# A change to a kernel

A Trainium2 kernel in Tile for eight cores. Each change is traced through the code before it is run; then its result is given, and at the end why.

## The inputs

From the reference program:

~~~python
kernel_name = 'mk_xattn_ffn_d1_seqx_r2_16bc8c'
~~~

The reference program's inputs, by name, type and shape, before any split over the cores:

~~~text
x: bfloat16 [4, 1024, 1024]
ctx_2048: bfloat16 [4, 1024, 1024]
L0_ffn_pweight: bfloat16 [1024, 1024, 4]
L0_ffn_nweight: bfloat16 [1024, 1024, 4]
L0_ffn_exps: bfloat16 [4]
L0_ffn_bexps: bfloat16 [4]
L0_ffn_mask_weight: bfloat16 [4]
L0_ffn_scale: bfloat16 [1]
L0_ffn_pbias: bfloat16 [1024, 4]
L0_ffn_nbias: bfloat16 [1024, 4]
L0_ffn_biasscale: bfloat16 [1]
~~~

## The kernel

This version passes the check below.

~~~python
from concourse import bass, mybir
from concourse.libnrt import CoreAddress, get_dma_mask_from_physical, logical_to_physical_core_id
BF = mybir.dt.bfloat16
F32 = mybir.dt.float32
ACT = mybir.ActivationFunctionType
ALU = mybir.AluOpType
ENG = mybir.EngineType
PSUM = bass.MemoryType.PSUM
EPS = 1e-5
MAGIC = 12582912.0
BIG = 1e30
L_MIN, L_MAX = 1e-18, 1e18
NJ = 4
NHP = 8
def input_shard_spec():
    batch = (("core_a", "core_b"), None, None)
    rows = (("core_a", "core_b", "hbm"), None, None)
    return {
        "x": batch,
        "ctx_2048": batch,
        "L0_ffn_pweight": rows,
        "L0_ffn_nweight": rows,
    }
def blocks_of(J):
    return [(2 * J + 1, 64, 64), (2 * J, 0, 128)] + [(t, 0, 128) for t in range(2 * J)]
def units_of(J):
    bl = blocks_of(J)
    if J == 0:
        return [[(hp, bl), (hp + 1, bl)] for hp in range(0, NHP, 2)]
    if J == 1:
        return [[(hp, bl)] for hp in range(NHP)]
    if J == 2:
        out = []
        for hp in range(0, NHP, 2):
            out += [[(hp, bl[:4])], [(hp, bl[4:]), (hp + 1, bl[:2])], [(hp + 1, bl[2:])]]
        return out
    return [u for hp in range(NHP) for u in ([(hp, bl[:4])], [(hp, bl[4:])])]
TUNE = {}
JORD = (0, 1, 2, 3)
DVE_MASK = (1, 2, 3)
class Plan:
    def __init__(self, rings, tune, lat=0.13, slack=0.1):
        self.tasks, self.of, self.marks, self.tune = [], {}, {}, tune
        self.rings = {k: [n, []] for k, n in rings.items()}
        self.lat, self.slack = lat, slack
    def add(self, key, eng, dur, fn, deps=(), takes=(), frees=(), marks=(), alts=None):
        if alts:
            eng = self.tune.get(("eng",) + key, eng)
            dur, run = alts[eng], fn
            fn = lambda: run(self.of[key]["eng"])
        kind = key if isinstance(key, str) or key[0] == "w" else key[:2]
        t = dict(key=key, eng=eng, dur=dur, fn=fn, deps=list(deps), takes=list(takes), frees=list(frees),
                 kind=kind, alts=alts, bias=self.tune.get(kind, 0.0))
        self.tasks.append(t)
        self.of[key] = t
        self.marks[key] = (key, dur)
        for k, off in marks:
            self.marks[k] = (key, off)
    def order(self):
        users = {t["key"]: [] for t in self.tasks}
        for t in self.tasks:
            for d in t["deps"]:
                users[self.marks[d][0]].append(t["key"])
        rank = {}
        def path(k):
            if k not in rank:
                rank[k] = 0.0
                rank[k] = self.of[k]["dur"] + max([self.lat + path(u) for u in users[k]], default=0.0)
            return rank[k]
        for t in self.tasks:
            path(t["key"])
        start, free, released, held = {}, {}, {}, {}
        out = []
        def ring_at(name, more):
            n, log = self.rings[name]
            i = len(log) + more - n
            return 0.0 if i < 0 else released.get((name, log[i]) if i < len(log) else None)
        def after_deps(t):
            at = 0.0
            for d in t["deps"]:
                k, off = self.marks[d]
                at = max(at, start[k] + off + (0.0 if self.of[k]["eng"] == t["eng"] else self.lat))
            return at
        def rings_for(t, at):
            picks, more = [], {}
            for names, label in t["takes"]:
                best = None
                for nm in names:
                    r = ring_at(nm, more.get(nm, 0))
                    if r is not None and (best is None or r < best[0] - 1e-9 and best[0] > at):
                        best = (r, nm)
                if best is None:
                    return None
                at = max(at, best[0])
                picks.append((best[1], label))
                more[best[1]] = more.get(best[1], 0) + 1
            return at, picks
        waits = {t["key"]: len(t["deps"]) for t in self.tasks}
        avail = [(t, 0.0) for t in self.tasks if not t["deps"]]
        while avail:
            per = {}
            for n, (t, at) in enumerate(avail):
                r = rings_for(t, at) if t["takes"] else (at, ())
                if r is not None:
                    a = max(r[0], free.get(t["eng"], 0.0))
                    per.setdefault(t["eng"], []).append((a, n, r[1], rank[t["key"]] + t["bias"]))
            assert per, [t["key"] for t, _ in avail]
            best = None
            for c in per.values():
                t0 = min(q[0] for q in c) + self.slack
                q = max((q for q in c if q[0] <= t0), key=lambda q: q[3])
                if best is None or q[0] < best[0]:
                    best = q
            a, n, picks, _ = best
            t = avail.pop(n)[0]
            for nm, label in picks:
                self.rings[nm][1].append(label)
                held[label] = nm
            start[t["key"]] = a
            free[t["eng"]] = a + t["dur"]
            for label in t["frees"]:
                released[held[label], label] = a + t["dur"] + self.lat
            out.append((a, t))
            for u in users[t["key"]]:
                waits[u] -= 1
                if not waits[u]:
                    avail.append((self.of[u], after_deps(self.of[u])))
        assert len(out) == len(self.tasks)
        self.held = held
        return out
def kernel(tc, ins, outs):
    nc = tc.nc
    x_d, ctx_d = ins["x"], ins["ctx_2048"]
    p_d, n_d = ins["L0_ffn_pweight"], ins["L0_ffn_nweight"]
    out_d = outs[0]
    group = [list(range(8))]
    par = nc.sync.partition_id() % 2
    gpar = nc.gpsimd.partition_id() % 2
    with (
        tc.sbuf_pool(name="keep", bufs=1) as keep,
        tc.sbuf_pool(name="stage", bufs=5) as stage,
        tc.sbuf_pool(name="work", bufs=2) as work,
        tc.sbuf_pool(name="small", bufs=4) as small,
        tc.tile_pool(name="ps_s", bufs=3, space=PSUM) as ps_s,
        tc.tile_pool(name="ps_o", bufs=1, space=PSUM) as ps_o,
        tc.tile_pool(name="ps_m", bufs=1, space=PSUM) as ps_m,
    ):
        ctx = [stage.tile([128, 1024], BF, name="ctx") for _ in range(8)]
        x = keep.tile([128, NJ, 1024], BF, name="x")
        v = keep.tile([128, 8, 16, 66], BF, name="v")
        kT = keep.tile([128, NHP, 1024], BF, name="kT")
        qT = keep.tile([128, NJ, NHP, 128], BF, name="qT")
        pn = keep.tile([128, 2, 4096], BF, name="pn")
        th = pn
        wsh = keep.tile([128, 8, 128], BF, name="wsh")
        wall = [keep.tile([128, 8, 4, 128], BF, name="wall%d" % g) for g in range(2)]
        pts = [keep.tile([128, 2, 1024], BF, name="pt%d" % i) for i in range(4)]
        pts0 = [keep.tile([128, 2, 256], BF, name="pz%d" % i) for i in range(NHP)]
        x1 = keep.tile([128, NJ, 1024], BF, name="x1")
        ev = [keep.tile([128, 2, 7, 512], BF, name="ev%d" % J) for J in range(NJ)]
        bias_b = keep.tile([128, 1024], BF, name="bias_b")
        inv = keep.tile([128, NJ, 16], F32, name="inv")
        safe = keep.tile([128, 8], BF, name="safe")
        safes = keep.tile([128, 8, 8], BF, name="safes")
        n_safe = keep.tile([128, 1], mybir.dt.int32, name="n_safe")
        x_rows = x_d[0].rearrange("(J p c) d -> c J p d", p=128, c=2)
        def load_x(J):
            nc.sync.dma_start(out=x[:, J, :], in_=x_rows[bass.ds(par, 1), J].rearrange("c p d -> p (c d)"))
        def load_ctx(t):
            nc.sync.dma_start(out=ctx[t][:], in_=ctx_d[0][128 * t : 128 * t + 128, :])
        def load_w(i, h):
            src = (p_d, n_d)[i].rearrange("o i n -> o (i n)")
            nc.sync.dma_start(out=pn[:, i, 2048 * h : 2048 * h + 2048], in_=src[:, 2048 * h : 2048 * h + 2048])
        def small_load(name, n):
            t = keep.tile([128, n], BF, name=name.lower())
            nc.scalar.dma_start(out=t[:], in_=ins["L0_ffn_" + name][:].unsqueeze(0).to_broadcast([128, n]))
            return t
        exps, bexps = small_load("exps", 4), small_load("bexps", 4)
        maskw = small_load("mask_weight", 4)
        scale, bscale = small_load("scale", 1), small_load("biasscale", 1)
        pb = keep.tile([128, 8, 4], BF, name="pb")
        nb = keep.tile([128, 8, 4], BF, name="nb")
        nc.scalar.dma_start(out=pb[:], in_=ins["L0_ffn_pbias"].rearrange("(p j) n -> p j n", j=8))
        nc.scalar.dma_start(out=nb[:], in_=ins["L0_ffn_nbias"].rearrange("(p j) n -> p j n", j=8))
        ident = keep.tile([128, 128], BF, name="ident")
        both = keep.tile([128, 2, 128], BF, name="both")
        step = keep.tile([128, 128], BF, name="step")
        eye2 = keep.tile([128, 2, 64], BF, name="eye2")
        past2 = keep.tile([128, 2, 64], BF, name="past2")
        past = keep.tile([128, 64], BF, name="past")
        mhalf = keep.tile([128, 1], F32, name="mhalf")
        ones = keep.tile([128, 128], BF, name="ones")
        warm = keep.tile([128, 1], F32, name="warm")
        def constants():
            nc.vector.memset(ident[:], 0.0)
            nc.vector.memset(both[:], 0.0)
            nc.vector.memset(mhalf[:], -0.5)
            nc.vector.memset(v[:, :, :, 64:66], 1.0)
            for pt in pts0 + pts:
                nc.vector.memset(pt[:, :, 0:64], 0.0)
            nc.vector.memset(ones[:], 1.0)
            nc.vector.memset(past2[:], 1.0)
            nc.scalar.activation(warm[:], mhalf[:], ACT.Exp)
            nc.gpsimd.affine_select(
                ident[:], ident[:], pattern=[[-1, 128]], compare_op=ALU.not_equal, fill=1.0, base=0,
                channel_multiplier=1,
            )
            for c in range(2):
                for h in range(2):
                    nc.gpsimd.affine_select(
                        both[64 * h : 64 * h + 64, c, :], both[64 * h : 64 * h + 64, c, :], pattern=[[-1, 128]],
                        compare_op=ALU.is_ge, fill=-BIG, base=c, channel_multiplier=2,
                    )
            for blk in range(2):
                nc.gpsimd.tensor_copy(eye2[0:64, blk, :], ident[0:64, 0:64])
                nc.gpsimd.tensor_copy(eye2[64:128, blk, :], ident[64:128, 64:128])
        def past_mask():
            for c in range(2):
                nc.gpsimd.affine_select(
                    past2[:, c, :], past2[:, c, :], pattern=[[2, 64]], compare_op=ALU.is_ge, fill=0.0, base=c,
                    channel_multiplier=-1,
                )
            nc.gpsimd.tensor_copy(past[:], past2[:, bass.ds(gpar, 1), :].rearrange("p c f -> p (c f)"))
        def mask_past(J, hp):
            d = pt_of[J, hp][:, :, 64:192].rearrange("p e (b j) -> p e b j", b=2)
            nc.vector.tensor_tensor(
                d, d, past[:].unsqueeze(1).unsqueeze(1).to_broadcast([128, 2, 2, 64]), op=ALU.mult
            )
        def parity_mask():
            nc.gpsimd.tensor_copy(step[:], both[:, bass.ds(gpar, 1), :].rearrange("p c f -> p (c f)"))
        def ln_stats(src):
            st = small.tile([128, 2, 6], F32, name="st")
            for k in range(2):
                nc.vector.bn_stats(st[:, k, :], src[:, 512 * k : 512 * k + 512])
            return ln_aggr(st)
        def ln_aggr(st):
            mv = small.tile([128, 2], F32, name="mv")
            nc.vector.bn_aggr(mv[:], st[:])
            return mv
        def ln_rs(mv):
            rs = small.tile([128, 1], F32, name="rs")
            nc.gpsimd.tensor_scalar(rs[:], mv[:, 1:2], EPS, 1.0, op0=ALU.add, op1=ALU.mult)
            nc.gpsimd.tensor_tensor(rs[:], rs[:], mhalf[:], op=ALU.pow)
            return mv, rs
        def ln_apply(src, dst, mv, rs):
            nc.vector.tensor_scalar(dst, src, mv[:, 0:1], rs[:], op0=ALU.subtract, op1=ALU.mult)
        def bank(key, dtype, n):
            pool, name = {"m": (ps_m, "misc"), "s": (ps_s, "s"), "o": (ps_o, "po")}[plan.held[key]]
            return pool.tile([128, n], dtype, name=name)
        live = {}
        def turn(key, src):
            live[key] = bank(key, BF, 1024)
            for i in range(8):
                nc.tensor.transpose(live[key][:, 128 * i : 128 * i + 128], src[:, 128 * i : 128 * i + 128], ident[:])
        def turned(key, dst, eng="DVE"):
            (nc.vector.tensor_copy if eng == "DVE" else nc.scalar.copy)(
                dst, live[key][:].rearrange("p (i f) -> p i f", i=8)
            )
        def copy_v(t, eng):
            dst, src = v[:, t, :, 0:64], ctx[t][:].rearrange("p (h d) -> p h d", d=64)
            if eng is nc.scalar:
                nc.scalar.copy(dst, src)
            else:
                eng.tensor_copy(dst, src)
        xn, xst = {}, {}
        def stats_x(J):
            xst[J] = ln_stats(x[:, J, :])
        def norm_x(J):
            xn[J] = work.tile([128, 1024], BF, name="xn")
            ln_apply(x[:, J, :], xn[J][:], *xst[J])
        pt_of, at_of, cols_of, po_of, exps_due = {}, {}, {}, {}, {}
        n_pt, at_of_hq = [0], {}
        def scores(J, unit, key):
            s = ps_s.tile([128, 2, 512], F32, name="s")
            c, due = 0, []
            for hp, blocks in unit:
                if (J, hp) not in pt_of:
                    if J:
                        pt_of[J, hp] = pts[n_pt[0] % len(pts)]
                        n_pt[0] += 1
                    else:
                        pt_of[J, hp] = pts0[hp]
                    at_of[J, hp], cols_of[J, hp] = 64, {}
                pt, at, c0 = pt_of[J, hp], at_of[J, hp], c
                mask = bool(blocks[0][1]) and J not in DVE_MASK
                if mask:
                    for e in range(2):
                        r = slice(64 * e, 64 * e + 64)
                        nc.tensor.matmul(
                            s[:, e, c : c + 128], step[r, :], eye2[r].rearrange("p b j -> p (b j)"),
                            start=c == 0, stop=False, skip_group_check=True,
                        )
                for t, q0, w in blocks:
                    for e in range(2):
                        r = slice(64 * e, 64 * e + 64)
                        nc.tensor.matmul(
                            s[:, e, c : c + w], kT[r, hp, 128 * t : 128 * t + 128], qT[r, J, hp, q0 : q0 + w],
                            start=c == 0 and not mask, stop=True, skip_group_check=True,
                        )
                    cols_of[J, hp][t] = at + (c - c0) - (128 - w)
                    c += w
                due.append((pt, at, s, c0, c))
                at_of[J, hp] = at + c - c0
            exps_due[key] = due
        def exps_of(key):
            for pt, at, s, c0, c in exps_due[key]:
                nc.scalar.activation(pt[:, :, at : at + c - c0], s[:, :, c0:c], ACT.Exp, scale=0.125)
        def values(J, hp):
            pt, cols, hq = pt_of[J, hp], cols_of[J, hp], hp // 2
            if hp % 2 == 0:
                po_of[J, hq] = ps_o.tile([128, 4, 65], F32, name="po")
            po = po_of[J, hq]
            order = list(range(2 * J + 2))
            for e in range(2):
                for i, t in enumerate(order):
                    nc.tensor.matmul(
                        po[:, 2 * (hp % 2) + e, :], pt[:, e, cols[t] : cols[t] + 128], v[:, t, 2 * hp + e, 0:65],
                        start=i == 0, stop=i == len(order) - 1,
                    )
        def attended(J, hq):
            po = po_of[J, hq]
            rl = inv[:, J, 4 * hq : 4 * hq + 4].unsqueeze(2)
            nc.vector.reciprocal(rl, po[:, :, 64:65])
            at_of_hq[J, hq] = at_sb = small.tile([128, 4, 64], BF, name="at_sb")
            nc.vector.tensor_tensor(at_sb[:], po[:, :, 0:64], rl.to_broadcast([128, 4, 64]), op=ALU.mult)
        def add_x(J, hq, eng):
            sl, at_sb = slice(256 * hq, 256 * hq + 256), at_of_hq[J, hq]
            eng.tensor_tensor(x1[:, J, sl], at_sb[:].rearrange("p h d -> p (h d)"), x[:, J, sl], op=ALU.add)
        cn = keep.tile([128, 4], F32, name="cn")
        diag = keep.tile([128, 4, 128], BF, name="diag")
        def prep_tanh():
            nc.scalar.activation(cn[:], maskw[:], ACT.Tanh, scale=0.5)
        def prep_cn():
            nc.gpsimd.tensor_scalar(cn[:], cn[:], 1.0, 0.25, op0=ALU.add, op1=ALU.mult)
            nc.gpsimd.tensor_tensor(cn[:], cn[:], exps[:], op=ALU.mult)
            nc.gpsimd.tensor_tensor(cn[:], cn[:], scale[:].to_broadcast([128, 4]), op=ALU.mult)
        def prep_diag():
            for n in range(4):
                nc.scalar.activation(diag[:, n, :], ident[:], ACT.Copy, scale=cn[:, n : n + 1])
        def tanh_w(i, q):
            sl = slice(1024 * q, 1024 * q + 1024)
            nc.scalar.activation(pn[:, i, sl], pn[:, i, sl], ACT.Tanh, scale=0.5)
        def soft_w(q, eng):
            sl = slice(1024 * q, 1024 * q + 1024)
            eng.tensor_tensor(pn[:, 0, sl], pn[:, 0, sl], pn[:, 1, sl], op=ALU.subtract)
        def build_w(g):
            wv = pn[:, 0, :].rearrange("p (i n) -> p i n", n=4)
            live["bw", g] = wp = bank(("bw", g), F32, 512)
            for k in range(4):
                ib = 4 * g + k
                for n in range(4):
                    nc.tensor.matmul(
                        wp[:, 128 * k : 128 * k + 128], wv[:, 128 * ib : 128 * ib + 128, n], diag[:, n, :],
                        start=n == 0, stop=n == 3,
                    )
        def built_w(g):
            nc.vector.tensor_copy(wsh[:, 4 * g : 4 * g + 4, :], live["bw", g][:].rearrange("p (k f) -> p k f", k=4))
        bias_t = {}
        def bias_sum():
            d = small.tile([128, 8, 4], F32, name="bd")
            nc.vector.tensor_tensor(d[:], pb[:], nb[:], op=ALU.subtract)
            nc.vector.tensor_tensor(d[:], d[:], bexps[:].unsqueeze(1).to_broadcast([128, 8, 4]), op=ALU.mult)
            r = small.tile([128, 8], F32, name="br")
            nc.vector.reduce_sum(r[:], d[:], axis=mybir.AxisListType.X)
            nc.vector.tensor_scalar(r[:], r[:], 1.0, -1.0, op0=ALU.min, op1=ALU.max)
            nc.vector.tensor_scalar(r[:], r[:], 15.0, MAGIC, op0=ALU.mult, op1=ALU.add)
            nc.vector.tensor_scalar(r[:], r[:], -MAGIC, 1.0 / 15.0, op0=ALU.add, op1=ALU.mult)
            rb = small.tile([128, 8], BF, name="brb")
            nc.vector.tensor_scalar(rb[:], r[:], bscale[:, 0:1], None, op0=ALU.mult)
            bias_t["rb"] = rb
        bias_row = nc.dram_tensor("bias_row", [1024], BF)
        def bias_put():
            nc.scalar.dma_start(out=bias_row[:].rearrange("(p j) -> p j", j=8), in_=bias_t["rb"][:])
        def bias_get():
            nc.scalar.dma_start(out=bias_b[:], in_=bias_row[:].unsqueeze(0).to_broadcast([128, 1024]))
        x1b, x2, x2T, x1cs, x1st = {}, {}, {}, {}, {}
        parts = (slice(0, 512), slice(512, 768), slice(768, 1024))
        def part_stats(J, k):
            if J not in x1cs:
                x1cs[J] = small.tile([128, 3, 6], F32, name="stx")
            nc.vector.bn_stats(x1cs[J][:, k, :], x1[:, J, parts[k]])
            if k == 2:
                x1st[J] = ln_aggr(x1cs[J])
        def ffn_bias(J):
            x1b[J] = work.tile([128, 1024], BF, name="x1b")
            nc.gpsimd.tensor_tensor(x1b[J][:], x1[:, J, :], bias_b[:], op=ALU.add)
        def ffn_norm(J):
            x2[J] = work.tile([128, 1024], BF, name="xn")
            ln_apply(x1[:, J, :], x2[J][:], *x1st[J])
        def ffn_turned(J):
            x2T[J] = work.tile([128, 8, 128], BF, name="x2T")
            turned(("T2", J), x2T[J][:])
        def chunks_of(J):
            return [(0, 4), (4, 8)] if J != JORD[-1] else [(0, 4), (4, 6), (6, 8)]
        def ffn_mm(J, h):
            live["F", J, h] = yp = bank(("F", J, h), F32, 512)
            a, b = chunks_of(J)[h]
            for ib in range(8):
                nc.tensor.matmul(
                    yp[:, 0 : 128 * (b - a)].rearrange("p (r f) -> p r f", r=b - a), x2T[J][:, ib, :],
                    wall[ib // 4][:, a:b, ib % 4, :], start=ib == 0, stop=ib == 7,
                )
        def ffn_out(J, h):
            a, b = chunks_of(J)[h]
            sl = slice(128 * a, 128 * b)
            nc.vector.tensor_tensor(x1[:, J, sl], live["F", J, h][:, 0 : 128 * (b - a)], x1b[J][:, sl], op=ALU.add)
        sems_of = {}
        for J in JORD:
            for h in range(len(chunks_of(J))):
                sems_of[J, h] = len(sems_of) + 2
        def ship(J, h):
            send(J, h, cc, cc.sems[sems_of[J, h]])
            store(J, h)
        def arrived(J, h):
            a, b = chunks_of(J)[h]
            return ev[J][:, a // 4, :, 128 * (a % 4) : 128 * (a % 4) + 128 * (b - a)]
        def send(J, h, cc, sem, entry=False):
            a, b = chunks_of(J)[h]
            for arm in tc.SwitchCoreId([ENG.Pool], n=128):
                r = arm.logical % 8
                base = arm.logical - r
                def phys(k):
                    return logical_to_physical_core_id(base + k, arm.node_id_4)
                if r == 0:
                    if entry:
                        cc.wait_entry_barrier(synchronizes=[arrived(J, h)])
                    inc = sum(get_dma_mask_from_physical(phys(k), phys(0)).bit_count() for k in range(1, 8))
                    cc.wait_inc(sem, inc, acquire=[arrived(J, h)])
                else:
                    to = CoreAddress.from_physical(phys(0))
                    cc.remote_dma(
                        arrived(J, h)[:, r - 1],
                        x1[:, J, 128 * a : 128 * b],
                        remote_sem=sem,
                        pid=to.pnc,
                        routing_id=to.rid,
                        dma_engine_mask=get_dma_mask_from_physical(phys(r), phys(0)),
                    )
        def store(J, h):
            a, b = chunks_of(J)[h]
            o = out_d.rearrange("b (J p c) d -> J p b c d", p=128, c=2)[J][:, :, :, 128 * a : 128 * b]
            two = b - a < 4
            def batch(q, b4):
                q.dma_start(out=o[:, b4], in_=arrived(J, h)[:, 2 * b4 - 1 : 2 * b4 + 1, :])
            for arm in tc.SwitchCoreId([ENG.SP], n=128):
                if arm.logical % 8 == 0:
                    nc.sync.dma_start(out=o[:, 0, 0], in_=x1[:, J, 128 * a : 128 * b])
                    nc.sync.dma_start(out=o[:, 0, 1], in_=arrived(J, h)[:, 0])
                    for b4 in (1,) if two else (1, 2, 3):
                        batch(nc.sync, b4)
            if two:
                for arm in tc.SwitchCoreId([ENG.Pool], n=128):
                    if arm.logical % 8 == 0:
                        for b4 in (2, 3):
                            batch(nc.gpsimd, b4)
        def count_safe():
            flat = inv[:].rearrange("p J h -> p (J h)")
            ge = small.tile([128, 64], F32, name="ge")
            nc.vector.tensor_scalar(ge[:], flat, 1.0 / L_MAX, None, op0=ALU.is_ge)
            le = small.tile([128, 64], F32, name="le")
            nc.vector.tensor_scalar(le[:], flat, 1.0 / L_MIN, None, op0=ALU.is_le)
            nc.vector.tensor_tensor(ge[:], ge[:], le[:], op=ALU.mult)
            one = small.tile([128, 1], F32, name="one")
            nc.vector.reduce_sum(one[:], ge[:], axis=mybir.AxisListType.X)
            nc.vector.tensor_copy(safe[:], one[:].to_broadcast([128, 8]))
        def share_safe():
            sem = cc.sems[2 + len(sems_of)]
            inc = cc.remote_dma_broadcast_einops(safes[:], safe[:], remote_sem=sem, repeat="R p i -> S p R i")
            cc.wait_inc(sem, inc, acquire=[safes[:]])
        def sum_safe():
            live["safe"] = tot = bank("safe", F32, 512)
            nc.tensor.matmul(
                tot[0:1, 0:64], ones[:, 0:1], safes[:].rearrange("p r i -> p (r i)"), start=True, stop=True
            )
        def total_safe():
            one = small.tile([128, 1], F32, name="one")
            nc.vector.reduce_sum(one[0:1, :], live["safe"][0:1, 0:64], axis=mybir.AxisListType.X)
            nc.vector.tensor_copy(n_safe[0:1, :], one[0:1, :])
        def allowed_keys():
            two = work.tile([128, 2, 512], BF, name="x1b")
            nc.gpsimd.memset(two[:], 1.0)
            for c in range(2):
                nc.gpsimd.affine_select(
                    two[:, c, 0:256], two[:, c, 0:256], pattern=[[-1, 256]], compare_op=ALU.is_ge, fill=0.0, base=c,
                    channel_multiplier=2,
                )
            m = work.tile([128, 2, 512], BF, name="xn")
            nc.gpsimd.tensor_copy(m[:, 0, 0:256], two[:, bass.ds(gpar, 1), 0:256].rearrange("p c f -> p (c f)"))
            nc.vector.tensor_scalar(m[:, 1, 0:256], m[:, 0, 0:256], 3e38, -3e38, op0=ALU.mult, op1=ALU.add)
            return m
        def exact_attention(J, m):
            nk = 256 * (J + 1)
            for h in range(16):
                hp, r = h // 2, slice(64 * (h % 2), 64 * (h % 2) + 64)
                s = ps_s.tile([128, 1024], F32, name="s")
                for k in range(0, nk, 512):
                    w = min(512, nk - k)
                    nc.tensor.matmul(s[:, k : k + w], qT[r, J, hp, :], kT[r, hp, k : k + w], start=True, stop=True)
                nc.vector.tensor_tensor(s[:, nk - 256 : nk], s[:, nk - 256 : nk], m[:, 0, 0:256], op=ALU.mult)
                nc.vector.tensor_tensor(s[:, nk - 256 : nk], s[:, nk - 256 : nk], m[:, 1, 0:256], op=ALU.add)
                top = small.tile([128, 1], F32, name="top")
                nc.vector.reduce_max(top[:], s[:, 0:nk], axis=mybir.AxisListType.X)
                nc.vector.tensor_scalar(top[:], top[:], -0.125, None, op0=ALU.mult)
                p = work.tile([128, 1024], BF, name="x1b")
                l = small.tile([128, 1], F32, name="l")
                nc.scalar.activation(p[:, 0:nk], s[:, 0:nk], ACT.Exp, bias=top[:], scale=0.125, accum_out=l[:])
                tp = ps_m.tile([128, 1024], BF, name="misc")
                for t in range(2 * J + 2):
                    nc.tensor.transpose(tp[:, 128 * t : 128 * t + 128], p[:, 128 * t : 128 * t + 128], ident[:])
                pT = work.tile([128, 8, 128], BF, name="x2T")
                nc.vector.tensor_copy(pT[:].rearrange("p t q -> p (t q)")[:, 0:nk], tp[:, 0:nk])
                po = ps_o.tile([128, 64], F32, name="po")
                for t in range(2 * J + 2):
                    nc.tensor.matmul(po[:], pT[:, t, :], v[:, t, h, 0:64], start=t == 0, stop=t == 2 * J + 1)
                nc.vector.reciprocal(l[:], l[:])
                sl = slice(64 * h, 64 * h + 64)
                nc.vector.scalar_tensor_tensor(x1[:, J, sl], po[:], l[:], x[:, J, sl], op0=ALU.mult, op1=ALU.add)
        def exact_ffn(J, cc):
            st = small.tile([128, 2, 6], F32, name="st")
            for k in range(2):
                nc.vector.bn_stats(st[:, k, :], x1[:, J, 512 * k : 512 * k + 512])
            x1st[J] = ln_rs(ln_aggr(st))
            ffn_bias(J)
            ffn_norm(J)
            plan.held.update({("T2", J): "m", ("F", J, 0): "m", ("F", J, 1): "m"})
            turn(("T2", J), x2[J][:])
            ffn_turned(J)
            for h in range(len(chunks_of(J))):
                plan.held["F", J, h] = "m"
                ffn_mm(J, h)
                ffn_out(J, h)
                send(J, h, cc, cc.sems[sems_of[J, h] - 2], entry=J == 0 and h == 0)
                store(J, h)
        def gather_w(g):
            inc = cc.remote_dma_broadcast_einops(
                wall[g][:], wsh[:, 4 * g : 4 * g + 4, :], remote_sem=cc.sems[g], repeat="R p i o -> S p R i o"
            )
            cc.wait_inc(cc.sems[g], inc, acquire=[wall[g][:]])
        rings = {"s": 3, "o": 1, "m": 1, "pt": 4, "xn": 2, "x1b": 2, "x2T": 2}
        plan = Plan(rings, TUNE, slack=TUNE.get("slack", 0.1))
        add = plan.add
        loads = [("c", 0), ("x", 0), ("c", 1), ("w", 0, 0), ("w", 1, 0), ("x", 1), ("c", 2), ("c", 3), ("w", 0, 1),
                 ("w", 1, 1), ("x", 2), ("c", 4), ("c", 5), ("x", 3), ("c", 6), ("c", 7)]
        add("power", "DMA", 2.8, lambda: None)
        for key in loads:
            deps = ["power"]
            if key[0] == "c":
                t = key[1]
                if t >= 5:
                    deps += [("cv", t - 5), ("Tc", t - 5)]
                fn = lambda t=t: load_ctx(t)
            elif key[0] == "x":
                fn = lambda J=key[1]: load_x(J)
            else:
                fn = lambda i=key[1], h=key[2]: load_w(i, h)
            add(key, "DMA", 1.46 if key[0] == "w" else 0.73, fn, deps)
        add("small", "DMA2", 9.5, lambda: None)
        add("ident", "Pool", 2.6, lambda: None)
        add("masks", "Pool", 2.6, parity_mask, ["ident"])
        add("past", "Pool", 0.7, past_mask, ["masks"])
        add("prep_tanh", "ACT", 0.1, prep_tanh, ["small"])
        add("prep_cn", "Pool", 0.6, prep_cn, ["prep_tanh"])
        add("prep_diag", "ACT", 0.8, prep_diag, ["prep_cn"])
        add("bias_sum", "DVE", 1.4, bias_sum, ["small"])
        add("bias_put", "ACT", 0.1, bias_put, ["bias_sum"])
        add("bias_get", "ACT", 0.1, bias_get, ["bias_put"])
        add("bias", "DMA3", 5.0, lambda: None, ["bias_get"])
        nc_eng = {"ACT": nc.scalar, "Pool": nc.gpsimd, "DVE": nc.vector}
        for t in range(8):
            add(("cv", t), "ACT" if t < 2 else "Pool", 0.95, lambda e, t=t: copy_v(t, nc_eng[e]), [("c", t)],
                alts={"ACT": 0.95, "Pool": 0.98, "DVE": 0.36})
            add(("Tc", t), "PE", 1.06 if t < 2 else 0.6, lambda t=t: turn(("Tc", t), ctx[t][:]), [("c", t), "ident"],
                takes=[(("m", "s"), ("Tc", t))])
            add(("Kc", t), "DVE", 0.6, lambda e, t=t: turned(("Tc", t), kT[:, :, 128 * t : 128 * t + 128], e),
                [("Tc", t)], frees=[("Tc", t)], alts={"DVE": 0.6, "ACT": 0.93})
        for J in range(NJ):
            add(("st", J), "DVE", 1.35, lambda J=J: stats_x(J), [("x", J)])
            add(("rs", J), "Pool", 0.8, lambda J=J: xst.__setitem__(J, ln_rs(xst[J])), [("st", J)])
            add(("xn", J), "DVE", 0.46, lambda J=J: norm_x(J), [("rs", J)], takes=[(("xn",), ("xn", J))])
            add(("Tx", J), "PE", 0.6 if J else 1.06, lambda J=J: turn(("Tx", J), xn[J][:]), [("xn", J), "ident"],
                takes=[(("m", "s"), ("Tx", J))], frees=[("xn", J)])
            add(("Qx", J), "DVE", 0.6, lambda e, J=J: turned(("Tx", J), qT[:, J], e), [("Tx", J)],
                frees=[("Tx", J)], alts={"DVE": 0.6, "ACT": 0.93})
        def unit_pe(u, J):
            return sum(0.066 * (len(bl) - (0.5 if bl[0][1] else 0) + (bl[0][1] > 0 and J not in DVE_MASK)) for _, bl in u)
        def unit_act(u):
            return sum(0.06 + 1.667e-3 * sum(w for _, _, w in bl) for _, bl in u)
        seen, chain = set(), []
        for n_J, J in enumerate(JORD):
            units = units_of(J)
            done = {}
            for i in range(0, len(units), 2):
                pair = units[i : i + 2]
                key = ("S", J, i)
                deps = [("Qx", J), "masks"] + [("Kc", t) for t in range(2 * J + 2)] + chain[-1:]
                takes = [(("s",), ("s", J, i + k)) for k in range(len(pair))]
                for u in pair:
                    for hp, _ in u:
                        if J and (J, hp) not in seen:
                            seen.add((J, hp))
                            takes.append((("pt",), ("pt", J, hp)))
                d = [unit_pe(u, J) for u in pair]
                add(key, "PE", sum(d) + 0.25,
                    lambda J=J, i=i, pair=pair: [scores(J, u, (J, i + k)) for k, u in enumerate(pair)],
                    deps, takes=takes, marks=[(("u", J, i), d[0] + 0.12)])
                for k, u in enumerate(pair):
                    add(("E", J, i + k), "ACT", unit_act(u), lambda J=J, n=i + k: exps_of((J, n)),
                        [key if k else ("u", J, i)] + ([("E", J, i + k - 1)] if i + k else []),
                        frees=[("s", J, i + k)])
                    for hp, bl in u:
                        done.setdefault(hp, []).append(("E", J, i + k))
                        if J in DVE_MASK and bl[0][1]:
                            add(("M", J, hp), "DVE", 0.24, lambda J=J, hp=hp: mask_past(J, hp),
                                [("E", J, i + k), "past"])
                            done[hp].append(("M", J, hp))
                chain.append(key)
            for hp in range(NHP):
                hq = hp // 2
                add(("V", J, hp), "PE", 0.066 * (2 * J + 2) + 0.05, lambda J=J, hp=hp: values(J, hp),
                    done[hp] + [("cv", t) for t in range(2 * J + 2)]
                    + ([("V", J, hp - 1)] if hp else [("V", JORD[n_J - 1], 7)] if n_J else []),
                    takes=[] if hp % 2 else [(("o",), ("o", J, hq))], frees=[("pt", J, hp)] if J else [])
                if hp % 2:
                    add(("N", J, hq), "DVE", 0.6, lambda J=J, hq=hq: attended(J, hq), [("V", J, hp)],
                        frees=[("o", J, hq)])
                    add(("A", J, hq), "DVE", 0.25, lambda e, J=J, hq=hq: add_x(J, hq, nc_eng[e]), [("N", J, hq)],
                        alts={"DVE": 0.25, "Pool": 0.7})
        for q in range(4):
            for i in range(2):
                add(("tw", i, q), "ACT", 0.9, lambda i=i, q=q: tanh_w(i, q), [("w", i, q // 2)])
            add(("sw", q), "DVE", 0.63, lambda e, q=q: soft_w(q, nc_eng[e]), [("tw", 0, q), ("tw", 1, q)],
                alts={"DVE": 0.63, "Pool": 2.2})
        for g in range(2):
            add(("bw", g), "PE", 1.15, lambda g=g: build_w(g), [("sw", 2 * g), ("sw", 2 * g + 1), "prep_diag"],
                takes=[(("m", "s"), ("bw", g))])
            add(("wc", g), "DVE", 0.6, lambda g=g: built_w(g), [("bw", g)], frees=[("bw", g)])
            add(("gi", g), "Pool", 0.2, lambda g=g: gather_w(g), [("wc", g)] + ([("gi", 0)] if g else []))
            add(("ga", g), "GATHER", 4.8, lambda: None, [("gi", g)])
        last_f, last_w = [], []
        for J in JORD:
            add(("p", J, 0), "DVE", 0.62, lambda J=J: part_stats(J, 0), [("A", J, 0), ("A", J, 1)])
            add(("p", J, 1), "DVE", 0.33, lambda J=J: part_stats(J, 1), [("A", J, 2), ("p", J, 0)])
            add(("p", J, 2), "DVE", 0.45, lambda J=J: part_stats(J, 2), [("A", J, 3), ("p", J, 1)])
            add(("rs2", J), "Pool", 0.8, lambda J=J: x1st.__setitem__(J, ln_rs(x1st[J])), [("p", J, 2)])
            add(("xb", J), "Pool", 2.15, lambda J=J: ffn_bias(J), ["bias", ("rs2", J)],
                takes=[(("x1b",), ("x1b", J))])
            add(("n2", J), "DVE", 0.46, lambda J=J: ffn_norm(J), [("rs2", J)], takes=[(("xn",), ("x2", J))])
            add(("T2", J), "PE", 0.6, lambda J=J: turn(("T2", J), x2[J][:]), [("n2", J)],
                takes=[(("m", "s"), ("T2", J))], frees=[("x2", J)])
            add(("C2", J), "DVE", 0.6, lambda J=J: ffn_turned(J), [("T2", J)], takes=[(("x2T",), ("x2T", J))],
                frees=[("T2", J)])
            nh = len(chunks_of(J))
            for h in range(nh):
                w = (chunks_of(J)[h][1] - chunks_of(J)[h][0]) / 4
                add(("F", J, h), "PE", 2.15 * w, lambda J=J, h=h: ffn_mm(J, h),
                    [("C2", J), ("ga", 0), ("ga", 1)] + last_f, takes=[(("m", "s"), ("F", J, h))],
                    frees=[("x2T", J)] if h == nh - 1 else [])
                add(("Y", J, h), "DVE", 0.68 * w, lambda J=J, h=h: ffn_out(J, h), [("F", J, h), ("xb", J)],
                    frees=[("F", J, h)] + ([("x1b", J)] if h == nh - 1 else []))
                add(("sh", J, h), "Pool", 0.4, lambda J=J, h=h: ship(J, h), [("Y", J, h)])
                add(("fly", J, h), "FLY", 0.0, lambda: None, [("sh", J, h)], marks=[(("in", J, h), 3.3)])
                add(("wr", J, h), "WR", (2.95 if w == 1 else 1.5) + (1.7 if J == JORD[-1] and h == nh - 1 else 0.0), lambda: None, [("in", J, h)] + last_w)
                last_f, last_w = [("F", J, h)], [("wr", J, h)]
        add("count_safe", "DVE", 0.6, count_safe, [("N", JORD[-1], 3)])
        add("share_safe", "Pool", 0.2, share_safe, ["count_safe"])
        add("fly_safe", "FLY", 3.0, lambda: None, ["share_safe"])
        add("sum_safe", "PE", 0.1, sum_safe, ["fly_safe"], takes=[(("m", "s"), "safe")])
        add("total_safe", "DVE", 0.2, total_safe, ["sum_safe"], frees=["safe"])
        shared = [w[:] for w in wall] + [e[:] for e in ev] + [safes[:]]
        with (
            tc.collective(replica_groups=group, shared_outs=shared, sems=3 + len(sems_of)) as cc,
            tc.manual_schedule(),
        ):
            constants()
            for _, t in plan.order():
                t["fn"]()
        total = nc.values_load(n_safe[0:1, 0:1], min_val=0, max_val=65536 * 8)
        with tc.If(total < 65536 * 8):
            with tc.collective(replica_groups=group, shared_outs=[e[:] for e in ev], sems=len(sems_of)) as cc:
                m = allowed_keys()
                for J in range(NJ):
                    exact_attention(J, m)
                    exact_ffn(J, cc)
~~~

## The check

Each version is built for the chip and then run in the instruction-level simulator with its race detector on. The run must end, and the outputs must be finite and agree with the reference within bounds. A version can fail by a data race, a semaphore race, a deadlock, NaN or inf, wrong values, a read of memory that it has not written, or a refusal by the build. The simulator fills memory that was never written with NaN and refuses most reads of bytes that still belong to an earlier tile. Tile gives a tile its slot at its first write; tiles of one tag take their slots in the order in which the code first writes them, while other ready work may be reordered; a deadlock over slots is found when the kernel is built.

## Change 1, to the kernel above

~~~diff
--- before.py
+++ after.py
@@ -38,6 +38,7 @@
 TUNE = {}
 JORD = (0, 1, 2, 3)
 DVE_MASK = (1, 2, 3)
+PAIRED = (2, 3)
 class Plan:
     def __init__(self, rings, tune, lat=0.13, slack=0.1):
         self.tasks, self.of, self.marks, self.tune = [], {}, {}, tune
@@ -50,7 +51,7 @@
             fn = lambda: run(self.of[key]["eng"])
         kind = key if isinstance(key, str) or key[0] == "w" else key[:2]
         t = dict(key=key, eng=eng, dur=dur, fn=fn, deps=list(deps), takes=list(takes), frees=list(frees),
-                 kind=kind, alts=alts, bias=self.tune.get(kind, 0.0))
+                 kind=kind, alts=alts, bias=self.tune.get(kind, 0.0) + (self.tune.get(key, 0.0) if key != kind else 0.0))
         self.tasks.append(t)
         self.of[key] = t
         self.marks[key] = (key, dur)
@@ -136,19 +137,21 @@
     group = [list(range(8))]
     par = nc.sync.partition_id() % 2
     gpar = nc.gpsimd.partition_id() % 2
+    vpar = nc.vector.partition_id() % 2
     with (
         tc.sbuf_pool(name="keep", bufs=1) as keep,
         tc.sbuf_pool(name="stage", bufs=5) as stage,
         tc.sbuf_pool(name="work", bufs=2) as work,
         tc.sbuf_pool(name="small", bufs=4) as small,
+        tc.sbuf_pool(name="stats", bufs=8) as stats,
         tc.tile_pool(name="ps_s", bufs=3, space=PSUM) as ps_s,
         tc.tile_pool(name="ps_o", bufs=1, space=PSUM) as ps_o,
         tc.tile_pool(name="ps_m", bufs=1, space=PSUM) as ps_m,
     ):
-        ctx = [stage.tile([128, 1024], BF, name="ctx") for _ in range(8)]
+        ctx = [stage.tile([128, 1024], BF, name="ctx") for _ in range(8 + len(PAIRED))]
         x = keep.tile([128, NJ, 1024], BF, name="x")
         v = keep.tile([128, 8, 16, 66], BF, name="v")
-        kT = keep.tile([128, NHP, 1024], BF, name="kT")
+        kT = [keep.tile([128, 2, NHP, 128], BF, name="kT%d" % i) for i in range(4)]
         qT = keep.tile([128, NJ, NHP, 128], BF, name="qT")
         pn = keep.tile([128, 2, 4096], BF, name="pn")
         th = pn
@@ -168,6 +171,11 @@
             nc.sync.dma_start(out=x[:, J, :], in_=x_rows[bass.ds(par, 1), J].rearrange("c p d -> p (c d)"))
         def load_ctx(t):
             nc.sync.dma_start(out=ctx[t][:], in_=ctx_d[0][128 * t : 128 * t + 128, :])
+        ctx_rows = ctx_d[0].rearrange("(i c p) d -> c i p d", p=128, c=2)
+        def load_own(n):
+            nc.sync.dma_start(
+                out=ctx[8 + n][:], in_=ctx_rows[bass.ds(par, 1), PAIRED[n]].rearrange("c p d -> p (c d)")
+            )
         def load_w(i, h):
             src = (p_d, n_d)[i].rearrange("o i n -> o (i n)")
             nc.sync.dma_start(out=pn[:, i, 2048 * h : 2048 * h + 2048], in_=src[:, 2048 * h : 2048 * h + 2048])
@@ -229,16 +237,16 @@
         def parity_mask():
             nc.gpsimd.tensor_copy(step[:], both[:, bass.ds(gpar, 1), :].rearrange("p c f -> p (c f)"))
         def ln_stats(src):
-            st = small.tile([128, 2, 6], F32, name="st")
+            st = stats.tile([128, 2, 6], F32, name="st")
             for k in range(2):
                 nc.vector.bn_stats(st[:, k, :], src[:, 512 * k : 512 * k + 512])
             return ln_aggr(st)
         def ln_aggr(st):
-            mv = small.tile([128, 2], F32, name="mv")
+            mv = stats.tile([128, 2], F32, name="mv")
             nc.vector.bn_aggr(mv[:], st[:])
             return mv
         def ln_rs(mv):
-            rs = small.tile([128, 1], F32, name="rs")
+            rs = stats.tile([128, 1], F32, name="rs")
             nc.gpsimd.tensor_scalar(rs[:], mv[:, 1:2], EPS, 1.0, op0=ALU.add, op1=ALU.mult)
             nc.gpsimd.tensor_tensor(rs[:], rs[:], mhalf[:], op=ALU.pow)
             return mv, rs
@@ -294,7 +302,7 @@
                     for e in range(2):
                         r = slice(64 * e, 64 * e + 64)
                         nc.tensor.matmul(
-                            s[:, e, c : c + w], kT[r, hp, 128 * t : 128 * t + 128], qT[r, J, hp, q0 : q0 + w],
+                            s[:, e, c : c + w], kT[t // 2][r, t % 2, hp, :], qT[r, J, hp, q0 : q0 + w],
                             start=c == 0 and not mask, stop=True, skip_group_check=True,
                         )
                     cols_of[J, hp][t] = at + (c - c0) - (128 - w)
@@ -377,7 +385,7 @@
         parts = (slice(0, 512), slice(512, 768), slice(768, 1024))
         def part_stats(J, k):
             if J not in x1cs:
-                x1cs[J] = small.tile([128, 3, 6], F32, name="stx")
+                x1cs[J] = stats.tile([128, 3, 6], F32, name="stx")
             nc.vector.bn_stats(x1cs[J][:, k, :], x1[:, J, parts[k]])
             if k == 2:
                 x1st[J] = ln_aggr(x1cs[J])
@@ -411,6 +419,19 @@
         def ship(J, h):
             send(J, h, cc, cc.sems[sems_of[J, h]])
             store(J, h)
+        def swap_keys(n, i):
+            sem = cc.sems[3 + len(sems_of) + n]
+            for arm in tc.SwitchCoreId([ENG.Pool], n=128):
+                r = arm.logical % 8
+                def phys(k):
+                    return logical_to_physical_core_id(arm.logical - r + k, arm.node_id_4)
+                to = CoreAddress.from_physical(phys(r ^ 1))
+                mine, other = kT[i][:, r % 2], kT[i][:, 1 - r % 2]
+                cc.remote_dma(
+                    mine, mine, remote_sem=sem, pid=to.pnc, routing_id=to.rid,
+                    dma_engine_mask=get_dma_mask_from_physical(phys(r), phys(r ^ 1)),
+                )
+                cc.wait_inc(sem, get_dma_mask_from_physical(phys(r ^ 1), phys(r)).bit_count(), acquire=[other])
         def arrived(J, h):
             a, b = chunks_of(J)[h]
             return ev[J][:, a // 4, :, 128 * (a % 4) : 128 * (a % 4) + 128 * (b - a)]
@@ -493,9 +514,10 @@
             for h in range(16):
                 hp, r = h // 2, slice(64 * (h % 2), 64 * (h % 2) + 64)
                 s = ps_s.tile([128, 1024], F32, name="s")
-                for k in range(0, nk, 512):
-                    w = min(512, nk - k)
-                    nc.tensor.matmul(s[:, k : k + w], qT[r, J, hp, :], kT[r, hp, k : k + w], start=True, stop=True)
+                for t in range(2 * J + 2):
+                    nc.tensor.matmul(
+                        s[:, 128 * t : 128 * t + 128], qT[r, J, hp, :], kT[t // 2][r, t % 2, hp, :], start=True, stop=True
+                    )
                 nc.vector.tensor_tensor(s[:, nk - 256 : nk], s[:, nk - 256 : nk], m[:, 0, 0:256], op=ALU.mult)
                 nc.vector.tensor_tensor(s[:, nk - 256 : nk], s[:, nk - 256 : nk], m[:, 1, 0:256], op=ALU.add)
                 top = small.tile([128, 1], F32, name="top")
@@ -516,7 +538,7 @@
                 sl = slice(64 * h, 64 * h + 64)
                 nc.vector.scalar_tensor_tensor(x1[:, J, sl], po[:], l[:], x[:, J, sl], op0=ALU.mult, op1=ALU.add)
         def exact_ffn(J, cc):
-            st = small.tile([128, 2, 6], F32, name="st")
+            st = stats.tile([128, 2, 6], F32, name="st")
             for k in range(2):
                 nc.vector.bn_stats(st[:, k, :], x1[:, J, 512 * k : 512 * k + 512])
             x1st[J] = ln_rs(ln_aggr(st))
@@ -536,7 +558,7 @@
                 wall[g][:], wsh[:, 4 * g : 4 * g + 4, :], remote_sem=cc.sems[g], repeat="R p i o -> S p R i o"
             )
             cc.wait_inc(cc.sems[g], inc, acquire=[wall[g][:]])
-        rings = {"s": 3, "o": 1, "m": 1, "pt": 4, "xn": 2, "x1b": 2, "x2T": 2}
+        rings = {"s": 3, "o": 1, "m": 1, "pt": 4, "xn": 2, "x1b": 2, "x2T": 2, "at": 4}
         plan = Plan(rings, TUNE, slack=TUNE.get("slack", 0.1))
         add = plan.add
         loads = [("c", 0), ("x", 0), ("c", 1), ("w", 0, 0), ("w", 1, 0), ("x", 1), ("c", 2), ("c", 3), ("w", 0, 1),
@@ -547,13 +569,17 @@
             if key[0] == "c":
                 t = key[1]
                 if t >= 5:
-                    deps += [("cv", t - 5), ("Tc", t - 5)]
+                    deps += [("cv", t - 5)] + ([("Tc", t - 5)] if (t - 5) // 2 not in PAIRED else [])
                 fn = lambda t=t: load_ctx(t)
             elif key[0] == "x":
                 fn = lambda J=key[1]: load_x(J)
             else:
                 fn = lambda i=key[1], h=key[2]: load_w(i, h)
             add(key, "DMA", 1.46 if key[0] == "w" else 0.73, fn, deps)
+        for n in range(len(PAIRED)):
+            t = 3 + n
+            add(("k", n), "DMA", 0.73, lambda n=n: load_own(n),
+                ["power", ("cv", t)] + ([("Tc", t)] if t // 2 not in PAIRED else []))
         add("small", "DMA2", 9.5, lambda: None)
         add("ident", "Pool", 2.6, lambda: None)
         add("masks", "Pool", 2.6, parity_mask, ["ident"])
@@ -569,10 +595,19 @@
         for t in range(8):
             add(("cv", t), "ACT" if t < 2 else "Pool", 0.95, lambda e, t=t: copy_v(t, nc_eng[e]), [("c", t)],
                 alts={"ACT": 0.95, "Pool": 0.98, "DVE": 0.36})
-            add(("Tc", t), "PE", 1.06 if t < 2 else 0.6, lambda t=t: turn(("Tc", t), ctx[t][:]), [("c", t), "ident"],
-                takes=[(("m", "s"), ("Tc", t))])
-            add(("Kc", t), "DVE", 0.6, lambda e, t=t: turned(("Tc", t), kT[:, :, 128 * t : 128 * t + 128], e),
-                [("Tc", t)], frees=[("Tc", t)], alts={"DVE": 0.6, "ACT": 0.93})
+            if t // 2 not in PAIRED:
+                add(("Tc", t), "PE", 1.06 if t < 2 else 0.6, lambda t=t: turn(("Tc", t), ctx[t][:]),
+                    [("c", t), "ident"], takes=[(("m", "s"), ("Tc", t))])
+                add(("Kc", t), "DVE", 0.6, lambda e, t=t: turned(("Tc", t), kT[t // 2][:, t % 2], e), [("Tc", t)],
+                    frees=[("Tc", t)], alts={"DVE": 0.6, "ACT": 0.93})
+        for n, i in enumerate(PAIRED):
+            add(("Tk", n), "PE", 0.6, lambda n=n: turn(("Tk", n), ctx[8 + n][:]), [("k", n), "ident"],
+                takes=[(("m", "s"), ("Tk", n))])
+            add(("Kk", n), "DVE", 0.6,
+                lambda n=n, i=i: turned(("Tk", n), kT[i][:, bass.ds(vpar, 1)].rearrange("p c h f -> p (c h) f")),
+                [("Tk", n)], frees=[("Tk", n)])
+            add(("sk", n), "Pool", 0.4, lambda n=n, i=i: swap_keys(n, i), [("Kk", n)])
+            add(("kin", i), "FLY", 3.2, lambda: None, [("sk", n)])
         for J in range(NJ):
             add(("st", J), "DVE", 1.35, lambda J=J: stats_x(J), [("x", J)])
             add(("rs", J), "Pool", 0.8, lambda J=J: xst.__setitem__(J, ln_rs(xst[J])), [("st", J)])
@@ -585,19 +620,21 @@
             return sum(0.066 * (len(bl) - (0.5 if bl[0][1] else 0) + (bl[0][1] > 0 and J not in DVE_MASK)) for _, bl in u)
         def unit_act(u):
             return sum(0.06 + 1.667e-3 * sum(w for _, _, w in bl) for _, bl in u)
-        seen, chain = set(), []
+        seen, chain, first_e, pt_users = set(), [], [], []
         for n_J, J in enumerate(JORD):
             units = units_of(J)
             done = {}
             for i in range(0, len(units), 2):
                 pair = units[i : i + 2]
                 key = ("S", J, i)
-                deps = [("Qx", J), "masks"] + [("Kc", t) for t in range(2 * J + 2)] + chain[-1:]
+                deps = [("Qx", J), "masks"] + [("Kc", t) if t // 2 not in PAIRED else ("kin", t // 2) for t in range(2 * J + 2)] + chain[-1:] + first_e[-1:]
                 takes = [(("s",), ("s", J, i + k)) for k in range(len(pair))]
                 for u in pair:
                     for hp, _ in u:
                         if J and (J, hp) not in seen:
                             seen.add((J, hp))
+                            pt_users.append(("V", J, hp))
+                            deps += pt_users[-5:-4]
                             takes.append((("pt",), ("pt", J, hp)))
                 d = [unit_pe(u, J) for u in pair]
                 add(key, "PE", sum(d) + 0.25,
@@ -614,17 +651,19 @@
                                 [("E", J, i + k), "past"])
                             done[hp].append(("M", J, hp))
                 chain.append(key)
+                first_e.append(("E", J, i))
             for hp in range(NHP):
                 hq = hp // 2
                 add(("V", J, hp), "PE", 0.066 * (2 * J + 2) + 0.05, lambda J=J, hp=hp: values(J, hp),
                     done[hp] + [("cv", t) for t in range(2 * J + 2)]
-                    + ([("V", J, hp - 1)] if hp else [("V", JORD[n_J - 1], 7)] if n_J else []),
+                    + ([("V", J, hp - 1)] if hp % 2 else [("N", J, hq - 1)] if hp else [("N", JORD[n_J - 1], 3)] if n_J else []),
                     takes=[] if hp % 2 else [(("o",), ("o", J, hq))], frees=[("pt", J, hp)] if J else [])
                 if hp % 2:
                     add(("N", J, hq), "DVE", 0.6, lambda J=J, hq=hq: attended(J, hq), [("V", J, hp)],
+                        takes=[(("at",), ("at", J, hq))],
                         frees=[("o", J, hq)])
                     add(("A", J, hq), "DVE", 0.25, lambda e, J=J, hq=hq: add_x(J, hq, nc_eng[e]), [("N", J, hq)],
-                        alts={"DVE": 0.25, "Pool": 0.7})
+                        frees=[("at", J, hq)], alts={"DVE": 0.25, "Pool": 0.7})
         for q in range(4):
             for i in range(2):
                 add(("tw", i, q), "ACT", 0.9, lambda i=i, q=q: tanh_w(i, q), [("w", i, q // 2)])
@@ -666,9 +705,9 @@
         add("fly_safe", "FLY", 3.0, lambda: None, ["share_safe"])
         add("sum_safe", "PE", 0.1, sum_safe, ["fly_safe"], takes=[(("m", "s"), "safe")])
         add("total_safe", "DVE", 0.2, total_safe, ["sum_safe"], frees=["safe"])
-        shared = [w[:] for w in wall] + [e[:] for e in ev] + [safes[:]]
+        shared = [w[:] for w in wall] + [e[:] for e in ev] + [safes[:]] + [kT[i][:] for i in PAIRED]
         with (
-            tc.collective(replica_groups=group, shared_outs=shared, sems=3 + len(sems_of)) as cc,
+            tc.collective(replica_groups=group, shared_outs=shared, sems=3 + len(sems_of) + len(PAIRED)) as cc,
             tc.manual_schedule(),
         ):
             constants()
~~~

### Trace

1. The hunks in order.
 - `PAIRED = (2, 3)`, and a per-key bias in `Plan.add`.
 - `vpar` on VectorE; a pool `stats` (8 bufs); `ctx` becomes 10 tiles on the same 5 slots; `kT` is split into four [128,2,8,128] tiles.
 - `load_own`; `st`, `mv`, `rs`, `stx` move to `stats`; `scores` indexes `kT[t // 2][r, t % 2, hp, :]`.
 - `swap_keys`: a remote DMA of one half of `kT[i]` to core r^1, with semaphore 3+len(sems_of)+n.
 - `exact_attention` does one 128-column matmul per key tile.
 - Ring `"at": 4`; changed load deps; tasks `k`, `Tk`, `Kk`, `sk`, `kin`; `Tc`/`Kc` removed for t=4..7.
 - `first_e` and `pt_users` deps, V deps on N, larger `shared` and `sems`.

2. Space. Growth is small, but the total is near the limit, so in bytes: stage 10240, x 8192, v 16896, kT 16384, qT 8192, pn 16384, wsh 2048, wall 16384, pts 16384, pts0 8192, x1 8192, ev 57344, bias_b 2048, work 12288, diag 1024, masks and identities 1920, small keep tiles about 832. That is 202944. `small` keeps nine tags, about 1312 × 4 = 5248. `stats` is (64+32+32+96) × 8 = 1792. The total is 209984. The Trainium skill gives about 208 KiB usable, or 212992, so about 3 KB remain. The net growth is about 896 bytes. It fits.

3. Are the own-key loads the right rows? `"(i c p) d -> c i p d"` with p=128, c=2 makes row 256i+128c+p, which is key tile 2i+c. Core parity `par` with i=2 loads tile 4 or 5; with i=3, tile 6 or 7. `Kk` writes `kT[i][:, bass.ds(vpar, 1)]`, shape [128,1,8,128] merged to [128,8,128], which matches the PSUM view "p i f". `scores` reads t=4 as `kT[2][r,0]` and t=7 as `kT[3][r,1]`. The indices agree.

4. Do cores r and r^1 hold the same batch? The context and x are both sharded over core_a and core_b only, and `load_x` picks x's rows by parity. `store` puts even and odd neighbours into one b4: index 2·b4−1 is core 2·b4 and index 2·b4 is core 2·b4+1. So r^1 shares the batch. r % 2 and partition_id % 2 are the same parity, as the existing row layout requires.

5. Who writes each half before it is read? On core 0, DVE writes half 0 of kT[2]; core 1 sends its half 1 by `cc.remote_dma(mine, mine, ...)` to the same place on core 0. Core 0's `wait_inc(..., acquire=[other])` names half 1. The score task depends on `("kin", 2)`, after `("sk", 0)`, after `("Kk", 0)`. Both halves are covered: the own half by the DVE write, the other by the acquire. Nothing later overwrites kT, so the outgoing read has no late writer.

6. Can the partner's write meet a local write? Local DVE covers only vpar's half; the incoming write covers the opposite half. Bytes are disjoint, and kT[2], kT[3] have no earlier use, since constants never touch them and `Tc`/`Kc` for 4..7 are gone. Is the partner ready? `shared` now names both tiles. The exact path already sends with plain `cc.remote_dma` as a collective's first traffic, its sending arms writing no barrier line, with an explicit entry wait only in the arm that sends nothing. Here every arm sends, so the same form serves.

7. Semaphores. J=0..2 have 2 chunks and J=3 has 3, so len(sems_of)=9 and indices are 2..10. Gather uses 0 and 1, safe uses 11, swap uses 12 and 13; the count is 3+9+2=14. Each swap semaphore has one sender, and the awaited amount is the mask count for phys(r^1) to phys(r), the mask the partner sends with. No foreign increment can meet the wait.

8. Can Pool hang in the swap? Each arm sends before waiting, and the plan depends on no core id, so both cores have the same Pool order. The partner's send needs its own `Kk`, which needs `k`, `cv` 3 or 4 and PE work, all emitted earlier in a dependency order. No send waits on the other core's wait. No cycle.

9. Stage slots. The five slots first hold c0..c4; the load deps pair c5, c6, c7 with the readers of c0, c1, c2, k0 with those of c3, k1 with those of c4. k0 waits on `("cv", 3)` and `("Tc", 3)`, since 3//2=1 is not paired. k1 waits on `("cv", 4)` alone; c4 has no transpose now, so that is its only reader. If k0 were planned before c7, is there a free slot? c3's readers are already emitted by then, so one slot is releasable, and c7 likewise waits for c2's readers. Closed.

10. `Tk` takes a bank under ("m","s"), `bank` finds its held entry, and `Kk` frees it. The tile is 1024 bf16, 2 KiB, one bank. The DVE copy reads PSUM and writes SBUF in bf16, legal. `Kk` has no `alts`, so its lambda is called without an argument and `turned` defaults to DVE.

11. Do the new deps form a cycle? For J=1, hp 4, `pt_users[-5:-4]` is V(1,0); the first four give an empty slice. For J=2's first pair, hp 0 and 1 give V(1,4) and V(1,5). Of the score tasks, those need only earlier ones. `first_e[-1:]` is the previous pair's first exponent, which needs only that pair. V of even hp waits on N(J,hq−1), which waits on V(J,hp−1). All point backwards. The keys exist in `marks` when `order` runs.

12. The `at` ring of 4 matches `small` bufs of 4: N takes and A frees, so `at_sb` is never first written ahead of its slot's reader. The statistics tags on 8 slots have more slack than 4; chains `mv` to `rs` end in norm or `ffn_norm`.

13. Exact path: for J=3 eight matmuls fill s[:, 0:1024], four per bank, each with start and stop. The Trainium skill says start clears bits and not data, and no column accumulates across matmuls, so finished columns stay.

14. Weighing: no fault is found. The riskiest new access is the partner's write into `kT[i]` as possibly the first remote traffic of the collective; it is closed by `acquire=[other]`, the `shared` list and the disjoint halves. Some risk is left in how the builder treats a local write to a shared tile while the collective is open, which no printed line forbids. The forecast is a pass.

Verdict before the run: it passes the check (chance of passing: 73 in 100).

### Result

The version passed the check.

## Why change 1 passed

A near version deadlocked:

~~~text
concourse.bass_interp.DeadlockException: Deadlock detected!
Tile at_sb_844 (needed by I-845, InstTensorTensor from kernel.py::332) is waiting for a slot of tag 'at_sb' (without tag= or offset=, a tile's tag is its name) of pool 'small' (bufs=4); all of that tag's slots are held by at_sb_419, at_sb_439, at_sb_732, at_sb_798.
Tile po_847 (needed by I-848, InstMatmult from kernel.py::323) is waiting for a slot of tag 'po' (without tag= or offset=, a tile's tag is its name) of pool 'ps_o' (bufs=1); all of that tag's slots are held by po_803.
If the tiles on a line above must be live at the same time, raise bufs= for their tag or give some of them another tag.
[cut]
~~~

From that version to this one (the hunks that bear on the fault; 4 others are left out):

~~~diff
--- before.py
+++ after.py
@@ -558,5 +559,5 @@
             )
             cc.wait_inc(cc.sems[g], inc, acquire=[wall[g][:]])
-        rings = {"s": 3, "o": 1, "m": 1, "pt": 4, "xn": 2, "x1b": 2, "x2T": 2}
+        rings = {"s": 3, "o": 1, "m": 1, "pt": 4, "xn": 2, "x1b": 2, "x2T": 2, "at": 4}
         plan = Plan(rings, TUNE, slack=TUNE.get("slack", 0.1))
         add = plan.add
@@ -660,7 +661,8 @@
                 if hp % 2:
                     add(("N", J, hq), "DVE", 0.6, lambda J=J, hq=hq: attended(J, hq), [("V", J, hp)],
+                        takes=[(("at",), ("at", J, hq))],
                         frees=[("o", J, hq)])
                     add(("A", J, hq), "DVE", 0.25, lambda e, J=J, hq=hq: add_x(J, hq, nc_eng[e]), [("N", J, hq)],
-                        alts={"DVE": 0.25, "Pool": 0.7})
+                        frees=[("at", J, hq)], alts={"DVE": 0.25, "Pool": 0.7})
         for q in range(4):
             for i in range(2):
~~~

The most fragile place is tag `at_sb` in pool `small`, with 4 slots. `attended` first writes a tile in N, and `add_x` reads it last in A. Both run on DVE by default and stand in the order that `Plan.order` emits under `tc.manual_schedule()`. Nothing else makes the A of four tiles back come before a fifth N.

The lines that do are `"at": 4` in `rings`, `takes=[(("at",), ("at", J, hq))]` on N and `frees=[("at", J, hq)]` on A. `ring_at` returns None until the label four back has been released, so N cannot be emitted before that A.

The near version lacks these three. Its message shows `at_sb_844`, needed by I-845, waiting while four earlier `at_sb` tiles hold every slot. Likely the reader that would free one stood behind I-845 on DVE. `po_847` then waits for `po_803`, which I-845 likely reads.

The rule comes from the message: a tag's next tile waits until a slot is free. The `stats` pool removes a similar risk: the main phase writes `mv` and `rs` 8 times each and `st` and `stx` 4 times each, so 8 slots are never reused there. No message line shown has those tags stalling on 4 slots.

On a chip. No chip run of this version is shown, and a pass in the simulator leaves that open.

The trace in hindsight. The forecast was right. Step 12 decided it: the ring of 4 matches the 4 slots, with N taking and A freeing.

Step 8 is false in "Each arm sends before waiting": by default `cc.wait_inc` executes nothing and holds no engine; later accesses to `other` wait. Pool cannot hang at that `cc.wait_inc` for that stronger reason.

Step 6 rests on a guess in "so the same form serves"; the pass settles it for the simulator only. The pass also settles step 14's doubt over a local write to a shared tile. Step 14 put the riskiest access at the partner's write into `kT[i]`, while the near run failed at `at_sb`. Step 11 is inexact in "which needs only that pair": for i above 0 that exponent also waits for `("E", J, i + k - 1)` with k = 0, the exponent before it, which points backwards too, so its conclusion holds.

The sums recount: 209984 bytes, semaphores 12 and 13 of 14, V(1,0), V(1,4) and V(1,5).

To carry over. When a change reorders a planned kernel under a manual schedule, check for each pool tag reused there that the planner models its slots, with the writer taking and the last reader freeing a ring of the same size as `bufs`, or with deps of each reusing writer on the readers of an earlier tile, as the `ctx` loads have, or that the tag has a slot for every tile.
